# A change to a kernel

A Trainium2 kernel in raw Bass. Each change is traced through the code before it is run; then its result is given, and at the end why.

## The inputs

The reference program's inputs, by name, type and shape:

~~~text
x: float32 [16, 128, 256]
fside_S2_0: float32 [128]
ctx_2048: float32 [16, 128, 256]
L0_attn_W_Q: float32 [16, 256, 128]
L0_attn_b_Q: float32 [16, 128]
L0_attn_W_K: float32 [16, 256, 128]
L0_attn_b_K: float32 [16, 128]
L0_attn_W_V: float32 [16, 256, 128]
L0_attn_b_V: float32 [16, 128]
L0_attn_W_O: float32 [16, 128, 256]
L0_attn_b_O: float32 [256]
L0_xattn_k: float32 [16, 256]
L0_ffn_gate_w: float32 [16, 256]
L0_ffn_expert_gate_up: float32 [16, 352, 256]
L0_ffn_expert_down: float32 [16, 256, 176]
L0_ffn_shared_gate_up: float32 [1408, 256]
L0_ffn_shared_down: float32 [256, 704]
L0_ffn_shared_gate_vec: float32 [1, 256]
~~~

## The kernel

This version passes the check below. Parts that the changes do not touch are left out, as marked.

~~~python
import numpy as np
import concourse.bass as bass
from concourse import mybir
from contextlib import ExitStack
F32 = mybir.dt.float32
F32R = mybir.dt.float32r
ALU = mybir.AluOpType
ACT = mybir.ActivationFunctionType
AX = mybir.AxisListType
BATCH, SEQ, D = 16, 128, 256
HEADS, DH = 16, 128
PAIRS = HEADS // 2
GB = 4
GROUPS = BATCH // GB
GT = GB * SEQ
# ... lines 16 to 19 left out
SCALE = float(DH) ** -0.5
# ... lines 21 to 27 left out
FILTERS = SEQ // RANKS
# ... lines 29 to 34 left out
TOKENS = BATCH * SEQ
# ... lines 36 to 44 left out
TURN_AT = (2, 2, 0, 1, 0, 1)
# ... lines 46 to 52 left out
def decoder(nc, x_in, wqkv_in, bqk_in, bv_in, wo_in, bo_in, trig_in, mask_in, ident_in,
# ... lines 54 to 58 left out
    with ExitStack() as ctx:
# ... lines 60 to 65 left out
        banks = [bank(f"bank{i}") for i in range(8)]
        x = sb("x", [128, BATCH, D])
        ident = sb("ident", [128, 128])
        stats = sb("stats", [128, BATCH, 6])
        mv = sb("mv", [128, BATCH, 2])
        rstd = sb("rstd", [128, BATCH])
        var = sb("var", [128, BATCH])
        newton = sb("newton", [128, BATCH])
# ... lines 74 to 78 left out
        route = sb("route", [128, 3 * EXPERTS + 2 + BATCH * TOPK + YBUFS])
# ... lines 80 to 85 left out
        pick_id = route[:, at:at + BATCH * TOPK].rearrange("p (b k) -> p b k", b=BATCH)
        spare_id = route[:, at + BATCH * TOPK:at + BATCH * TOPK + YBUFS]
# ... lines 88 to 92 left out
        logit = sb("logit", [128, BATCH, LG])
        top = sb("top", [128, BATCH, 8])
# ... lines 95 to 99 left out
        run = sb("run", [128, BATCH + 1, EXPERTS], BF16)
        pos = sb("pos", [128, GB, EXPERTS])
        destf = sb("destf", [128, GB, TOPK])
        dest = sb("dest", [128, BATCH * TOPK], U32)
        expw = sb("expw", [128, BATCH, TOPK + 1])
        wsum = sb("wsum", [128, BATCH])
        weight = sb("weight", [128, BATCH, TOPK])
        share = sb("share", [128, BATCH])
# ... lines 108 to 110 left out
        before = sb("before", [128, EXPERTS])
# ... lines 112 to 120 left out
        trig = sb("trig", [128, 2, GB, SEQ], c=tctx)
# ... lines 122 to 126 left out
        prob = [sb(f"prob{h}", [128, GB, SEQ], c=tctx) for h in range(2)]
        prob_t = [sb(f"prob_t{h}", [128, GB, SEQ], c=tctx) for h in range(2)]
        z_t = [sb(f"z_t{h}", [128, GB, SEQ], c=tctx) for h in range(2)]
# ... lines 130 to 134 left out
        mask = sb("mask", [128, SEQ], c=tctx)
        negmax = sb("negmax", [128, 2, GB], c=tctx)
        total = sb("total", [128, 2, GB], c=tctx)
        rtotal = sb("rtotal", [128, 2, GB], c=tctx)
# ... lines 139 to 142 left out
        score = banks[2:4]
        pt_bank, zt_bank = banks[4], banks[5]
        qk_bank = [proj[0], proj[1], pt_bank, proj[0]]
        v_bank = [proj[1], pt_bank]
# ... lines 147 to 152 left out
        v_t = sb("v_t", [128, CH * GB, SEQ], c=xctx)
# ... lines 154 to 158 left out
        c_t = sb("c_t", [128, CH * GB, SEQ], c=xctx)
        o_t = sb("o_t", [128, CH * GB, SEQ], c=xctx)
# ... lines 161 to 225 left out
        s_ready = sem("s_ready")
        s_taken = sem("s_taken")
        max_ready = sem("max_ready")
        exp_done = sem("exp_done")
        rtotal_ready = sem("rtotal_ready")
# ... lines 231 to 328 left out
        def _(sp):
# ... lines 330 to 336 left out
            def fill(n):
                rows = rows_dram[n * FILL:(n + 1) * FILL, :].rearrange("(n p r) d -> p n r d", p=128, r=4)
                sp.dma_start(rows, zeros[:].unsqueeze(1).to_broadcast([128, FILL // 512, 4, XW])).then_inc(zero_filled, 16)
            n = 0
            for p in range(PAIRS):
# ... lines 342 to 347 left out
                if p == 0:
                    sp.dma_start(bqk[:], bqk_in).then_inc(small_loaded, 16)
                    sp.dma_start(trig[:], trig_in).then_inc(small_loaded, 16)
                    sp.dma_start(mask[:], mask_in).then_inc(small_loaded, 16)
# ... lines 352 to 357 left out
                if p == 1:
# ... lines 359 to 361 left out
                    sp.dma_start(toep[:], bass.AP(tensor=kpad_in.tensor, offset=kpad_in.offset + 1,
                                                  ap=[[1, 128], [SEQ + D, FILTERS], [1, D]])).then_inc(conv_loaded, 16)
# ... lines 364 to 418 left out
            for j in range(BATCH // 2):
# ... lines 420 to 424 left out
            sp.wait_ge(stored, 16 * BATCH // 2)
# ... lines 426 to 428 left out
        def _(pe):
# ... lines 430 to 448 left out
            def token_logits(g, o):
                n = TURN_OF[True][g]
                hi, lo = th[TURN_AT[n]], tl[TURN_AT[n]]
# ... lines 452 to 454 left out
                for b in range(GB):
                    t = slice(b * 128, (b + 1) * 128)
                    last = product3_at(o[:, b * LG:(b + 1) * LG],
                                       [(hi[:, c, t], lo[:, c, t], gate_hi[:, c, :], gate_lo[:, c, :])
                                        for c in range(CH)], b)
                last.then_inc(logit_ready, 1)
            def token_ranks(g, bank):
# ... lines 462 to 470 left out
                if g == GROUPS - 1:
                    last = nc.tensor.matmul(bank[:, 128:128 + EXPERTS], count[:, 1, :], run[:, BATCH, :],
# ... lines 473 to 484 left out
            def transpose_probs(s, h, live):
# ... lines 486 to 490 left out
                for b in range(GB):
                    last = nc.tensor.transpose(pt_bank[:, b * 128:(b + 1) * 128],
                                               prob[h][:, b, :], ident[:])
# ... lines 494 to 527 left out
            def cross_skip(h, j, o):
                pe.wait_ge(skip_loaded, 2 * 16)
                pe.wait_ge(vcs_ready, h + 1)
                nc.tensor.matmul(o[:], same[:], vcs[:, 2 * j:2 * j + 2, :], start=True,
                                 stop=True).then_inc(skip_summed, 1)
# ... lines 533 to 577 left out
            def beside_second(g, p, live):
# ... lines 579 to 582 left out
                if p == 3:
                    cross_skip(h, 0, pt_bank)
                    pe.wait_ge(vt_taken, 2 * g)
                    cross_skip(h, 1, banks[1])
                else:
                    f = 4 * (p - 4)
                    cross_conv(h, f + 2, pt_bank)
# ... lines 590 to 608 left out
            def step(g, p, live, first):
                s = g * PAIRS + p
                if live(1):
                    q = (p - 1) % PAIRS
                    for half in range(2):
                        pe.wait_ge(qk_used, s * 4 - 2 + half)
                        for b in range(2):
                            t = (2 * half + b) * SEQ
                            last = product3(v_bank[half][:, b * 256:(b + 1) * 256],
                                            [(xt_hi[:, c, t:t + SEQ], xt_lo[:, c, t:t + SEQ],
# ... lines 619 to 651 left out
                for h in range(2):
# ... lines 653 to 656 left out
                    if live(1):
# ... lines 658 to 660 left out
                        if live(2):
                            pe.wait_ge(s_taken, s * 2 - 4 + h + 1)
                        for b in range(GB):
                            t = slice(b * SEQ, (b + 1) * SEQ)
                            last = nc.tensor.matmul(score[h][:, t], rot[0][h][:, t], rot[1][h][:, t],
                                                    start=True, stop=True)
                        last.then_inc(s_ready, 1)
# ... lines 668 to 711 left out
            def shared_up(k, i):
                n, q = k * SCH + i, SHARED_AT[k]
                if n == 0:
                    pe.wait_ge(gus_lo_done, 1)
                    pe.wait_ge(s_taken, 2 * PAIRS * GROUPS)
# ... lines 717 to 781 left out
            def conv(lo, hi, skipped=None):
                for f in range(lo, hi):
# ... lines 784 to 794 left out
            for j in range(2):
                pe.wait_ge(vt_taken, 2 * last + j + 1)
                cross_skip(last, j, banks[j])
# ... lines 798 to 868 left out
        def _(act):
# ... lines 870 to 881 left out
            def root(lo, hi):
# ... lines 883 to 885 left out
                nc.scalar.activation(rstd[:, lo:hi], newton[:, lo:hi], ACT.Sqrt).then_inc(rstd_ready, 1)
# ... lines 887 to 900 left out
                    if n == 1 and c == 0:
                        act.wait_ge(logit_ready, 1)
                    if n == 4 and c == 0:
                        act.wait_ge(gate_ready, SCH)
                        act.wait_ge(logit_ready, 3)
                    if n == 5 and c == 0:
                        act.wait_ge(gate_ready, 2 * SCH)
                    nc.scalar.copy(th[TURN_AT[n]][:, c, :], banks[c][:]).then_inc(th_done, 1)
            def beside_first(g, p, live):
                if g == 0 and p >= 4:
                    take_rows(p - 4)
                if g > 0 and p == 1:
                    take_turned(c_t, g - 1, ct_ready, ct_taken)
                if g == 1 and p == 1:
                    act.wait_ge(consts_loaded, 3 * 16)
                    nc.scalar.copy(gate_hi[:], gate[:]).then_inc(gate_hi_done, 1)
                if g > 1 and live(0) and p == 2:
                    tokens_high(g - 2)
                if g > 0 and live(0) and p == 3:
                    take_turned(v_t, g - 1, vt_ready, vt_taken)
            root(0, GB)
            split_hi(0)
            split_hi(1)
# ... lines 924 to 930 stand in the diff
                                                    accum_out=total[:, h, b:b + 1])
                    last.then_inc(exp_done, 1)
                if first and p == 1:
                    root(GB, BATCH)
                for half in range(2):
                    if live(1):
                        act.wait_ge(v_ready, s * 2 - 2 + half + 1)
                        if live(3):
# ... lines 939 to 952 stand in the diff
                beside_first(g, p, live)
                if live(2):
                    for i in range(4):
                        h = i % 2
                        if i < 2:
                            act.wait_ge(pt_ready, s * 2 - 4 + h + 1)
                            if live(3):
                                act.wait_ge(zt_ready, s * 2 - 6 + h + 1)
                            nc.scalar.copy(prob_t[h][:], pt_bank[:].rearrange("p (b n) -> p b n", b=GB)).then_inc(pt_taken, 1)
                        else:
                            act.wait_ge(zt_ready, s * 2 - 4 + h + 1)
# ... lines 964 to 969 stand in the diff
                    root((g - 2) * GB, (g - 1) * GB)
                if p == 2 and 0 < g < GROUPS:
                    root((g - 1) * GB, g * GB)
            attention(step)
            def expert_high(lo, hi):
                for e in range(lo, hi):
                    act.wait_ge(gue_loaded, 4 * 16)
                    if e >= EARLY:
                        act.wait_ge(back_ready, 2 * GROUPS)
                    nc.scalar.copy(gue_hi[:, e], gue_raw[:, e]).then_inc(gue_hi_done, 1)
            def shared_silu(k, i):
                n = k * SCH + i
                act.wait_ge(gate_ready, n + 1)
                if n > 1:
                    act.wait_ge(hm_done, n - 1)
                if i < SCH - 1:
                    nc.scalar.activation(sg[n % 2][:], banks[2 + i % 2][:], ACT.Silu).then_inc(sg_done, 1)
                else:
                    nc.scalar.activation(sg[n % 2][128 - SLAST:128, :], banks[2 + i % 2][0:SLAST, :],
                                         ACT.Silu).then_inc(sg_done, 1)
            act.wait_ge(gus_loaded, 16)
            nc.scalar.copy(gus_hi[:], gus_raw[:]).then_inc(gus_hi_done, 1)
            tokens_high(2)
            root(BATCH - GB, BATCH)
# ... lines 994 to 1005 left out
            root(BATCH - GB, BATCH)
# ... lines 1007 to 1040 left out
                if s < SLOTS:
                    slot_silu(s)
                if s + 2 < SLOTS:
                    slot_high(s + 2)
                if s >= 1:
                    slot_turned_take(s - 1)
            act.wait_ge(ey_taken, SLOTS)
            for i in range(YBUFS):
                act.wait_ge(y_stored[i], 16 * ((SLOTS - i + YBUFS - 1) // YBUFS))
            for i in range(SCH):
                shared_silu(GROUPS - 1, i)
        @block.gpsimd
        def _(pool):
            nc.gpsimd.memset(zeros[:], 0.0).then_inc(zero_ready, 1)
            pool.wait_ge(small_loaded, SMALL)
            for i in range(4):
                nc.gpsimd.tensor_copy(bv_wide[i][:],
                                      bv[:, 4 * i:4 * i + 4].unsqueeze(2).to_broadcast([128, 4, 128])).then_inc(bv_spread, 1)
            pool.wait_ge(bv_spread, 4)
            def core_step(g, p, live, first):
                s = g * PAIRS + p
                for m in range(2):
                    if live(0):
                        pool.wait_ge(qk_used, s * 4 + 2 * m + 2)
# ... lines 1065 to 1071 stand in the diff
                                                ALU.mult).then_inc(prob_ready[0], 1)
                        pool.wait_ge(prob_ready[0], s)
                if p == 5 and live(0):
                    pool.wait_ge(const_ready, 1)
                    pool.wait_ge(xhat_ready, g * GB + GB)
                    xg = x[:, g * GB:(g + 1) * GB, :]
                    nc.gpsimd.tensor_tensor(xg, xg, const[:].unsqueeze(1).to_broadcast([128, GB, D]),
                                            ALU.add).then_inc(const_added, 1)
                    pool.wait_ge(const_added, g + 1)
            def pool_rot(m, s):
                nc.gpsimd.tensor_tensor(rot[m][0][0:64, :], turn[m][0][0:64, :], turn[m][3][0:64, :],
                                        ALU.subtract).then_inc(rot_pool, 1)
                pool.wait_ge(rot_pool, s * 4 + 2 * m + 1)
                nc.gpsimd.tensor_tensor(rot[m][1][64:128, :], turn[m][1][64:128, :], turn[m][2][64:128, :],
                                        ALU.add).then_inc(rot_pool, 1)
                pool.wait_ge(rot_pool, s * 4 + 2 * m + 2)
            def scatter(g, lo, hi):
                pool.wait_ge(dest_ready, g + 1)
                for n in range(lo, hi):
                    at = g * GB * TOPK + n
                    nc.gpsimd.indirect_dma_start(
                        rows_dram, bass.IndirectOffsetOnAxis(ap=dest[:, at:at + 1], axis=0), xh[:, n // TOPK, :], None
                    ).then_inc(scattered[g], 16)
                pool.wait_ge(scattered[g], 16 * hi)
            def cross_skip(h):
                for j in range(2):
                    pool.wait_ge(skip_taken, 2 * h + j + 1)
                    xs = x[:, h * GB + 2 * j:h * GB + 2 * j + 2, :]
                    nc.gpsimd.tensor_tensor(xs, xs, vcs[:, 2 * j:2 * j + 2, :], ALU.add).then_inc(skip_added, 1)
            def cross_kv(h, f):
# ... lines 1102 to 1111 left out
                nc.gpsimd.tensor_tensor(kv[f % 4][:], c_t[:, :, ch].unsqueeze(3).to_broadcast(wide),
                                        v_t[:, :, ch].unsqueeze(2).to_broadcast(wide), ALU.mult).then_inc(kv_ready, 1)
            def step(g, p, live, first):
                core_step(g, p, live, first)
                if g > 0 and live(0) and 2 <= p < PAIRS - 2:
                    if p == 3:
                        cross_skip(g - 1)
# ... lines 1119 to 1122 left out
                        pool.wait_ge(zero_filled, 16 * (ROWS // FILL))
                    scatter(g - 2, 4 * (p - 4), 4 * (p - 3))
            attention(step)
            last = GROUPS - 1
            for f in range(4):
                cross_kv(last, f)
            cross_skip(last)
            for f in range(4, FILTERS):
                cross_kv(last, f)
                if f == 11:
                    scatter(2, 0, 8)
            scatter(2, 8, GB * TOPK)
            for e in range(EARLY):
                pool.wait_ge(gue_hi_done, e + 1)
                nc.gpsimd.tensor_tensor(gue_lo[:, e], gue_raw[:, e], gue_hi[:, e].bitcast(F32),
                                        ALU.subtract).then_inc(gue_lo_early, 1)
            scatter(last, 0, GB * TOPK)
            for s in range(SLOTS):
                pool.wait_ge(id_ready, s + 1)
                pool.wait_ge(ey_taken, s + 1)
                nc.gpsimd.indirect_dma_start(
                    picks_dram, bass.IndirectOffsetOnAxis(ap=pick_at[:, s:s + 1], axis=0), ysb[s % YBUFS][:], None
                ).then_inc(y_stored[s % YBUFS], 16)
        @block.vector
        def _(dve):
            counts = [0]
            rounds = [0]
            def token_stats(lo, hi, early=0):
                k = rounds[0]
                rounds[0] += 1
                done = counts[0]
                for b in range(max(lo, early), hi):
                    if k < 2:
                        dve.wait_ge(x_in_sem[b // GB], 16)
                    nc.vector.bn_stats(stats[:, b, :], x[:, b, :]).then_inc(stats_done, 1)
                for b in range(lo, hi):
                    dve.wait_ge(stats_done, done + b - lo + 1)
                    last = nc.vector.bn_aggr(mv[:, b, :], stats[:, b, :])
                last.then_inc(stats_done, 1)
                counts[0] = done + hi - lo + 1
                dve.wait_ge(stats_done, counts[0])
                r, v, n = rstd[:, lo:hi], var[:, lo:hi], newton[:, lo:hi]
                nc.vector.tensor_scalar(v, mv[:, lo:hi, 1], EPS, None, ALU.add).then_inc(var_ready, 1)
                dve.wait_ge(var_ready, 2 * k + 1)
                nc.vector.reciprocal(n, v).then_inc(var_ready, 1)
                dve.wait_ge(rstd_ready, k + 1)
                nc.vector.tensor_tensor(n, r, r, ALU.mult).then_inc(newton_done, 1)
                dve.wait_ge(newton_done, 4 * k + 1)
                nc.vector.tensor_tensor(n, n, v, ALU.mult).then_inc(newton_done, 1)
                dve.wait_ge(newton_done, 4 * k + 2)
                nc.vector.tensor_scalar(n, n, -0.5, 1.5, ALU.mult, ALU.add).then_inc(newton_done, 1)
                dve.wait_ge(newton_done, 4 * k + 3)
                nc.vector.tensor_tensor(r, r, n, ALU.mult).then_inc(newton_done, 1)
                dve.wait_ge(newton_done, 4 * k + 4)
            def normalise(dst, b, done):
                nc.vector.tensor_scalar(dst, x[:, b, :], mv[:, b, 0:1], rstd[:, b:b + 1],
                                        ALU.subtract, ALU.mult).then_inc(done, 1)
            token_stats(0, GB)
            dve.wait_ge(small_loaded, SMALL)
            def split_lo(n):
                dve.wait_ge(w_hi_done, n + 1)
                at = W_AT[n // CH]
                nc.vector.tensor_tensor(w_lo[:, at, n % CH, :], raw[n % 2][:],
                                        w_hi[:, at, n % CH, :].bitcast(F32), ALU.subtract).then_inc(w_lo_done, 1)
            def step(g, p, live, first):
                s = g * PAIRS + p
                if p == 0 and live(0):
                    for c in range(CH):
                        dve.wait_ge(xt_hi_done, g * 2 + c + 1)
                        nc.vector.tensor_tensor(xt_lo[:, c, :], proj[c][:], xt_hi[:, c, :].bitcast(F32),
                                                ALU.subtract).then_inc(xt_lo_done, 1)
                    if first:
                        split_lo(0)
                        split_lo(1)
                beside(g, p, live)
                if first and p == 1:
                    token_stats(GB, BATCH)
                if first and p < PAIRS - 1:
                    split_lo(2 * p + 2)
                    split_lo(2 * p + 3)
                if p == PAIRS - 1 and g < GROUPS - 1:
# ... lines 1204 to 1209 stand in the diff
                        for i in range(2):
                            dve.wait_ge(qk_ready, s * 4 + 2 * m + i + 1)
                            if i == 0 and live(1):
                                dve.wait_ge(rot_pool, s * 4 - 2 + 2 * m)
                                dve.wait_ge(rot_dve, s * 4 - 2 + 2 * m)
                            last = nc.vector.scalar_tensor_tensor(
                                turn_all[m][:, 2 * i:2 * i + 2, :], qk_bank[2 * m + i][:].unsqueeze(1).to_broadcast([128, 2, GT]),
# ... lines 1217 to 1233 stand in the diff
                        dve.wait_ge(qk_used, s * 4 + 2 * m + 2)
                        if live(1):
# ... lines 1236 to 1248 stand in the diff
                                            ALU.mult).then_inc(prob_ready[1], 1)
                if first and p == 1:
                    dve.wait_ge(const_summed, 1)
                    nc.vector.tensor_tensor(const[:], acc[0][:, 0:D], bo[:], ALU.add).then_inc(const_ready, 1)
            def cross_head(h):
                token_stats(h * GB, (h + 1) * GB)
                if h:
                    dve.wait_ge(vt_ready, 2 * h)
                for b in range(GB):
                    normalise(xn[:, b, :], h * GB + b, xn_ready)
                dve.wait_ge(xn_ready, GB * (h + 1))
                dve.wait_ge(skip_loaded, 2 * 16)
                dve.wait_ge(ctx_loaded, 16 * (h + 1))
                if h:
                    dve.wait_ge(skip_summed, 2 * h)
                    dve.wait_ge(skip_added, 2 * h)
                nc.vector.scalar_tensor_tensor(vcs[:], xn[:], skip[:], ctxg[:], ALU.mult, ALU.mult).then_inc(vcs_ready, 1)
            def cross_skip(h, j, o):
                dve.wait_ge(skip_summed, 2 * h + j + 1)
                b = slice(2 * j, 2 * j + 2)
                nc.vector.tensor_tensor(vcs[:, b, :], o[:].rearrange("p (b n) -> p b n", b=2),
                                        ctxg[:, b, :], ALU.mult).then_inc(skip_taken, 1)
            def cross_mult(h, f, o):
                u = FILTERS * h + f
                wide = [128, CH * GB, RANKS, RANKS]
                ch = slice(f * RANKS, (f + 1) * RANKS)
                dve.wait_ge(y_ready, u + 1)
                if u >= 2:
                    dve.wait_ge(o_ready, u - 1)
                nc.vector.tensor_tensor(zc[f % 2][:], o[:].rearrange("p (n j i) -> p n j i", j=RANKS, i=RANKS),
                                        c_t[:, :, ch].unsqueeze(2).to_broadcast(wide), ALU.mult).then_inc(y_taken, 1)
            def cross_sum(h, f):
# ... lines 1281 to 1284 left out
                nc.vector.tensor_reduce(o_t[:, :, f * RANKS:(f + 1) * RANKS], zc[f % 2][:], AX.X, ALU.add).then_inc(o_ready, 1)
            def cross_add(h):
                dve.wait_ge(skip_added, 2 * (h + 1))
                for j in range(2):
                    dve.wait_ge(back_ready, 2 * h + j + 1)
                    xs = x[:, h * GB + 2 * j:h * GB + 2 * j + 2, :]
                    nc.vector.tensor_tensor(xs, banks[j][:].rearrange("p (b n) -> p b n", b=2), xs,
                                            ALU.add).then_inc(back_added, 1)
# ... lines 1293 to 1307 left out
            def route_choose(g):
# ... lines 1309 to 1320 left out
                stepped(nc.vector.tensor_tensor(
                    h[:], iota.unsqueeze(1).unsqueeze(1).to_broadcast([128, GB, TOPK, EXPERTS]),
                    topf[:, :, 0:TOPK].unsqueeze(3).to_broadcast([128, GB, TOPK, EXPERTS]), ALU.is_equal))
                if g:
                    dve.wait_ge(rank_ready, g)
                with nc.allow_low_precision(reason="sums of four flags, of which one at most is set"):
                    stepped(nc.vector.tensor_reduce(chosen[:], h[:].rearrange("p b k e -> p b e k"), AX.X, ALU.add))
                for b in range(GB):
                    at = g * GB + b
                    last = nc.vector.tensor_tensor(run[:, at + 1, :], run[:, at, :], chosen[:, b, :], ALU.add)
# ... lines 1331 to 1334 left out
            def route_shift(g):
                bs = slice(g * GB, (g + 1) * GB)
                nc.vector.tensor_tensor(expw[:, bs, 0:TOPK], top[:, bs, 0:TOPK],
                                        top[:, bs, 0:1].to_broadcast([128, GB, TOPK]), ALU.subtract)
                nc.vector.tensor_scalar(expw[:, bs, TOPK], logit[:, bs, EXPERTS], -1.0, None, ALU.mult).then_inc(shifted, 1)
            def route_weights(g):
                bs = slice(g * GB, (g + 1) * GB)
                dve.wait_ge(exp_ready, g + 1)
                nc.vector.tensor_reduce(wsum[:, bs], expw[:, bs, 0:TOPK], AX.X, ALU.add)
                nc.vector.tensor_scalar(share[:, bs], expw[:, bs, TOPK], 1.0, None, ALU.add).then_inc(weight_step, 1)
                dve.wait_ge(weight_step, 3 * g + 1)
                nc.vector.reciprocal(wsum[:, bs], wsum[:, bs])
                nc.vector.reciprocal(share[:, bs], share[:, bs]).then_inc(weight_step, 1)
                dve.wait_ge(weight_step, 3 * g + 2)
                nc.vector.tensor_tensor(weight[:, bs], expw[:, bs, 0:TOPK],
                                        wsum[:, bs].unsqueeze(2).to_broadcast([128, GB, TOPK]), ALU.mult).then_inc(weight_step, 1)
                dve.wait_ge(weight_step, 3 * g + 3)
            def route_place(g, bank):
                dve.wait_ge(rank_ready, g + 1)
                nc.vector.tensor_tensor(pos[:], bank[:, 0:GB * EXPERTS].rearrange("p (b e) -> p b e", b=GB),
                                        ebase.unsqueeze(1).to_broadcast([128, GB, EXPERTS]), ALU.add).then_inc(rank_taken, 1)
                dve.wait_ge(rank_taken, g + 1)
                stepped(nc.vector.tensor_tensor(place[:], hit[g % 2][:], pos[:].unsqueeze(2).to_broadcast([128, GB, TOPK, EXPERTS]),
                                                ALU.mult))
                stepped(nc.vector.tensor_reduce(destf[:], place[:], AX.X, ALU.add))
# ... lines 1360 to 1364 left out
            def slot_table():
# ... lines 1366 to 1368 left out
                stepped(nc.vector.tensor_tensor(m, cnt[:].unsqueeze(2).to_broadcast(wide),
                                                tiles128.unsqueeze(1).to_broadcast(wide), ALU.is_gt))
                stepped(nc.vector.tensor_reduce(ntile[:], m, AX.X, ALU.add))
                stepped(nc.vector.tensor_tensor(m, iota.unsqueeze(1).to_broadcast(wide), iota.unsqueeze(2).to_broadcast(wide), ALU.is_le))
                stepped(nc.vector.tensor_tensor(m, m, ntile[:].unsqueeze(1).to_broadcast(wide), ALU.mult))
                stepped(nc.vector.tensor_reduce(ends[:], m, AX.X, ALU.add))
                nc.vector.tensor_scalar(skipped[:], ntile[:], -128.0, float(TOKENS), ALU.mult, ALU.add)
                stepped(nc.vector.tensor_scalar(before[:], ends[:], slot_n, None, ALU.is_le))
                stepped(nc.vector.tensor_tensor(skipped[:], skipped[:], before[:], ALU.mult))
                nc.vector.tensor_reduce(slot[:, 0:1], before[:], AX.X, ALU.add)
                stepped(nc.vector.tensor_reduce(slot[:, 1:2], skipped[:], AX.X, ALU.add))
                nc.vector.tensor_scalar(slot[:, 0:1], slot[:, 0:1], float(EXPERTS - 1), None, ALU.min)
                nc.vector.tensor_scalar(slot[:, 1:2], slot[:, 1:2], slot_row, None, ALU.add).then_inc(slot_ready, 1)
                dve.wait_ge(slot_ready, 1)
                nc.vector.tensor_scalar(diag[:], ident[:], slot[:, 0:1], None, ALU.mult).then_inc(diag_ready, 1)
            def slot_table_take():
                dve.wait_ge(slot_turned, 1)
                dve.wait_ge(spread, 1)
                nc.vector.tensor_copy(table[:], banks[1][0:2, 256:384]).then_inc(table_ready, 1)
                nc.vector.tensor_copy(slot_e[:], banks[1][:, 384:512]).then_inc(spread_taken, 1)
            def shared_mult(k, i):
                n = k * SCH + i
                dve.wait_ge(sg_done, n + 1)
                if n > 1:
                    dve.wait_ge(hm_used, n - 1)
                if i < SCH - 1:
                    dve.wait_ge(upb_ready, k * (SCH - 1) + i + 1)
                    nc.vector.tensor_tensor(hs[n % 2][:], banks[4 + i % 2][:], sg[n % 2][:], ALU.mult).then_inc(hm_done, 1)
                else:
                    h = slice(128 - SLAST, 128)
                    nc.vector.tensor_tensor(hs[n % 2][h, :], banks[2 + i % 2][h, :], sg[n % 2][h, :], ALU.mult).then_inc(hm_done, 1)
            def shared_add(k):
                dve.wait_ge(hm_used, SCH * (k + 1))
                for b in range(GB):
                    t = SHARED_OF[k] * GB + b
                    nc.vector.scalar_tensor_tensor(x[:, t, :], banks[6 + b // 2][:, (b % 2) * D:(b % 2 + 1) * D],
                                                   share[:, t:t + 1], x[:, t, :], ALU.mult, ALU.add).then_inc(acc_added, 1)
            def tokens_normal(g):
                token_stats(g * GB, (g + 1) * GB)
                if g:
                    dve.wait_ge(scattered[g - 1], 16 * GB * TOPK)
                for b in range(GB):
                    normalise(xh[:, b, 0:D], g * GB + b, xh_ready)
            def tokens_again(g):
                if g:
                    dve.wait_ge(tt_ready, CH * 4)
                for b in range(GB):
                    normalise(again[:, b, :], g * GB + b, xs_ready)
            def expert_low(e):
                dve.wait_ge(gue_hi_done, e + 1)
                nc.vector.tensor_tensor(gue_lo[:, e], gue_raw[:, e], gue_hi[:, e].bitcast(F32), ALU.subtract).then_inc(gue_lo_done, 1)
            def beside(g, p, live):
                h = g - 1
                if g == 1 and p == 1:
                    dve.wait_ge(gate_hi_done, 1)
                    nc.vector.tensor_tensor(gate_lo[:], gate[:], gate_hi[:].bitcast(F32), ALU.subtract).then_inc(gate_lo_done, 1)
                    nc.vector.memset(run[:, 0, :], 0.0).then_inc(run_zero, 1)
                    dve.wait_ge(run_zero, 1)
                    dve.wait_ge(consts_loaded, 3 * 16)
                if h > 0 and live(0):
                    if p == 1:
                        tokens_normal(h - 1)
                    if p == 2:
                        tokens_low(h - 1)
                    if p == 3:
                        logits_take(h - 1, zt_bank)
                        route_choose(h - 1)
                        route_shift(h - 1)
                    if p == 4:
                        route_place(h - 1, zt_bank)
                    if p == 5:
                        route_weights(h - 1)
                if g == GROUPS and p == 1:
                    tokens_normal(2)
                    dve.wait_ge(gus_hi_done, 1)
                    nc.vector.tensor_tensor(gus_lo[:], gus_raw[:], gus_hi[:].bitcast(F32), ALU.subtract).then_inc(gus_lo_done, 1)
                    tokens_low(2)
                if p == 0 and h > 0:
                    cross_add(h - 1)
                if p == 2 and h >= 0:
                    for i in range(2):
                        dve.wait_ge(wo_done, g * PAIRS)
                        dve.wait_ge(const_added, g)
                        xs = x[:, h * GB + 2 * i:h * GB + 2 * i + 2, :]
                        nc.vector.tensor_tensor(xs, acc[i][:].rearrange("p (b n) -> p b n", b=2), xs,
                                                ALU.add).then_inc(acc_taken, 1)
                if h < 0 or not live(0):
                    return
# ... lines 1457 to 1471 stand in the diff
                    cross_sum(h, f + 3)
            for b in range(GB):
                normalise(xhat[:, b, :], b, xhat_ready)
            attention(step)
            def conv(lo, hi):
                for f in range(lo, hi):
                    cross_mult(GROUPS - 1, f, banks[f % 2])
                    cross_sum(GROUPS - 1, f)
            last = GROUPS - 1
            dve.wait_ge(acc_taken, 2 * GROUPS)
            cross_head(last)
            logits_take(2, banks[0])
            shared_mult(0, 0)
            cross_skip(last, 0, banks[0])
            cross_skip(last, 1, banks[1])
            conv(0, 2)
            shared_mult(0, 1)
            conv(2, 3)
            route_choose(2)
            route_shift(2)
            shared_mult(0, 2)
            conv(3, 5)
            route_place(2, banks[1])
            conv(5, 6)
            shared_mult(0, 3)
            conv(6, 9)
            tokens_again(0)
            shared_mult(0, 4)
            conv(9, 12)
            tokens_low(3)
            shared_mult(0, 5)
            conv(12, FILTERS)
            route_weights(2)
            shared_mult(1, 0)
            shared_add(0)
            cross_add(last)
            dve.wait_ge(back_added, 2 * GROUPS)
            tokens_normal(last)
            shared_mult(1, 1)
            tokens_again(1)
            shared_mult(1, 2)
            tokens_low(4)
            shared_mult(1, 3)
            logits_take(last, banks[0])
            route_choose(last)
            route_shift(last)
            shared_mult(1, 4)
            route_place(last, banks[1])
            counts_take()
            shared_mult(1, 5)
            tokens_low(5)
            shared_add(1)
            e = EARLY
            for i in range(SCH):
                shared_mult(2, i)
                if i == 0:
                    slot_table()
                if i == 2:
                    slot_table_take()
                    route_weights(last)
                for _ in range(2):
                    if e < EXPERTS:
                        expert_low(e)
                        e += 1
# ... lines 1536 to 1542 left out
            def slot_mult(s):
                dve.wait_ge(es_done, s + 1)
                h = eh[s % 2][:, 0:INTER]
                nc.vector.tensor_tensor(h, banks[2 + s % 2][:, INTER:2 * INTER], h, ALU.mult).then_inc(eh_done, 1)
# ... lines 1547 to 1551 left out
            def slot_ids(s):
                dve.wait_ge(xe_loaded[s % 4], 16 * (s // 4 + 1))
                nc.vector.scalar_tensor_tensor(match[:], xe[s % 4][:, D:D + TOPK], slot_e[:, s:s + 1],
                                               xe[s % 4][:, D + TOPK:XW], ALU.is_equal, ALU.mult).then_inc(matched, 1)
                dve.wait_ge(matched, 2 * s + 1)
                nc.vector.tensor_reduce(found[:], match[:], AX.X, ALU.add).then_inc(matched, 1)
                dve.wait_ge(matched, 2 * s + 2)
                nc.vector.tensor_scalar(pick_at[:, s:s + 1], found[:], FAR, spare_id[:, s % YBUFS:s % YBUFS + 1],
                                        ALU.add, ALU.min).then_inc(id_ready, 1)
# ... lines 1561 to 1577 left out
            def combine(j):
                for k in range(TOPK):
                    for b in (2 * j, 2 * j + 1):
# ... lines 1581 to 1584 left out
                        nc.vector.scalar_tensor_tensor(x[:, b, :], yk[b % 8][:, k, :], weight[:, b, k:k + 1], x[:, b, :],
                                                       ALU.mult, ALU.add).then_inc(comb_done, 1)
# ... lines 1587 to 1595 left out
_INS = ["x", "wqkv", "bqk", "bv", "wo", "bo", "trig", "mask", "ident", "ctx", "skip", "kpad", "same", "turned", "gate",
        "gue", "gus", "down", "downs", "count", "route"]
def layouts(x, fside_S2_0, ctx_2048, L0_attn_W_Q, L0_attn_b_Q, L0_attn_W_K, L0_attn_b_K, L0_attn_W_V, L0_attn_b_V,
# ... lines 1599 to 1607 left out
    freqs = np.outer(np.arange(SEQ, dtype=np.float32),
# ... lines 1609 to 1621 left out
    ids = 1 + (n[:, :, None] * TOPK + 128 * TOPK * np.arange(BATCH)[:, None] + np.arange(TOPK)).reshape(128, -1) - int(FAR)
# ... lines 1623 to 1625 left out
    return {
# ... lines 1627 to 1633 left out
        "mask": np.where(np.tril(np.ones((SEQ, SEQ), bool)), 0.0, MASKED).astype(np.float32),
        "ident": np.eye(128, dtype=np.float32),
        "ctx": a(ctx_2048).transpose(1, 0, 2),
        "skip": a(fside_S2_0).reshape(SEQ, 1),
        "kpad": np.pad(a(L0_xattn_k), ((0, 0), (SEQ, 0))),
# ... lines 1639 to 1648 left out
def kernel(**inputs):
# ... lines 1650 to 1658 left out
    out = nc.dram_tensor("out", (SEQ, BATCH, D), F32, kind="ExternalOutput").ap()
# ... lines 1660 to 1662 left out
~~~

## The check

Each version is built for the chip and then run in the instruction-level simulator with its race detector on. The run must end, and the outputs must be finite and agree with the reference within bounds. A version can fail by a data race, a semaphore race, a deadlock, NaN or inf, wrong values, a read of memory that it has not written, or a refusal by the build. The simulator fills memory that was never written with NaN and refuses most reads of bytes that still belong to an earlier tile.

## Change 1, to the kernel above

~~~diff
--- before.py
+++ after.py
@@ -924,7 +924,7 @@
             def step(g, p, live, first):
                 s = g * PAIRS + p
                 def exps(h):
-                    act.wait_ge(max_ready, s * 2 - 4 + h + 1)
+                    act.wait_ge(max_ready, s * 2 - 2 + h + 1)
                     for b in range(GB):
                         last = nc.scalar.activation(prob[h][:, b, :], prob[h][:, b, :], ACT.Exp,
                                                     bias=negmax[:, h, b:b + 1],
@@ -939,14 +939,10 @@
                             act.wait_ge(zt_ready, s * 2 - 4)
                         nc.scalar.copy(v[(p - 1) % 2][:, 2 * half:2 * half + 2, :],
                                        v_bank[half][:].rearrange("p (b n) -> p b n", b=2)).then_inc(v_taken, 1)
-                    if half == 0 and live(2):
-                        exps(0)
                 if p == 0 and live(0):
                     for c in range(CH):
                         act.wait_ge(xt_ready, g * 2 + c + 1)
                         nc.scalar.copy(xt_hi[:, c, :], proj[c][:]).then_inc(xt_hi_done, 1)
-                if live(2):
-                    exps(1)
                 if first and p < PAIRS - 1:
                     split_hi(2 * p + 2)
                     split_hi(2 * p + 3)
@@ -964,6 +960,9 @@
                             if live(3):
                                 act.wait_ge(wo_done, s - 2)
                             nc.scalar.copy(z_t[h][:], zt_bank[:].rearrange("p (b n) -> p b n", b=GB)).then_inc(zt_taken, 1)
+                if live(1):
+                    exps(0)
+                    exps(1)
                 if p == 3 and g > 1 and live(0):
                     route_exp(g - 2)
                 if p == 1 and g > 1:
@@ -1065,7 +1064,7 @@
                         if live(1):
                             pool.wait_ge(s_ready, s * 2)
                         pool_rot(m, s)
-                    if m == 1 and live(1):
+                    if m == 0 and live(1):
                         pool.wait_ge(rtotal_ready, s * 2 - 1)
                         nc.gpsimd.tensor_tensor(prob[0][:], prob[0][:],
                                                 rtotal[:, 0, :].unsqueeze(2).to_broadcast([128, GB, SEQ]),
@@ -1204,6 +1203,18 @@
                     dve.wait_ge(xt_ready, g * 2 + 2)
                     for b in range(GB):
                         normalise(xhat[:, b, :], (g + 1) * GB + b, xhat_ready)
+                if live(1):
+                    for h in range(2):
+                        dve.wait_ge(s_ready, s * 2 - 2 + h + 1)
+                        nc.vector.scalar_tensor_tensor(
+                            prob[h][:], score[h][:].rearrange("p (b t) -> p b t", b=GB), SCALE,
+                            mask[:].unsqueeze(1).to_broadcast([128, GB, SEQ]), ALU.mult, ALU.add).then_inc(s_taken, 1)
+                        dve.wait_ge(s_taken, s * 2 - 2 + h + 1)
+                        nc.vector.tensor_reduce(negmax[:, h, :], prob[h][:], AX.X, ALU.max, negate=True).then_inc(max_ready, 1)
+                beside_scored(g, p, live)
+                def totals(h):
+                    dve.wait_ge(exp_done, s * 2 - 2 + h + 1)
+                    nc.vector.reciprocal(rtotal[:, h, :], total[:, h, :]).then_inc(rtotal_ready, 1)
                 for m in range(2):
                     t = turn[m]
                     if live(0):
@@ -1217,17 +1228,8 @@
                                 bqk[:, p, 2 * m + i:2 * m + i + 1],
                                 trig[:].rearrange("p a b t -> p a (b t)"), ALU.add, ALU.mult)
                             last.then_inc(qk_used, 1)
-                if live(1):
-                    for h in range(2):
-                        dve.wait_ge(s_ready, s * 2 - 2 + h + 1)
-                        nc.vector.scalar_tensor_tensor(
-                            prob[h][:], score[h][:].rearrange("p (b t) -> p b t", b=GB), SCALE,
-                            mask[:].unsqueeze(1).to_broadcast([128, GB, SEQ]), ALU.mult, ALU.add).then_inc(s_taken, 1)
-                        dve.wait_ge(s_taken, s * 2 - 2 + h + 1)
-                        nc.vector.tensor_reduce(negmax[:, h, :], prob[h][:], AX.X, ALU.max, negate=True).then_inc(max_ready, 1)
-                def totals(h):
-                    dve.wait_ge(exp_done, s * 2 - 2 + h + 1)
-                    nc.vector.reciprocal(rtotal[:, h, :], total[:, h, :]).then_inc(rtotal_ready, 1)
+                    if live(1):
+                        totals(m)
                 for m in range(2):
                     t = turn[m]
                     if live(0):
@@ -1236,13 +1238,10 @@
                             dve.wait_ge(s_ready, s * 2)
                         nc.vector.tensor_tensor(rot[m][1][0:64, :], t[0][64:128, :], t[3][64:128, :],
                                                 ALU.subtract).then_inc(rot_dve, 1)
-                    if m == 0 and live(1):
-                        totals(0)
                     if live(0):
                         nc.vector.tensor_tensor(rot[m][0][64:128, :], t[1][0:64, :], t[2][0:64, :],
                                                 ALU.add).then_inc(rot_dve, 1)
                 if live(1):
-                    totals(1)
                     dve.wait_ge(rtotal_ready, s * 2)
                     nc.vector.tensor_tensor(prob[1][:], prob[1][:],
                                             rtotal[:, 1, :].unsqueeze(2).to_broadcast([128, GB, SEQ]),
@@ -1457,15 +1456,21 @@
                 if p == 2:
                     dve.wait_ge(acc_taken, 2 * g)
                     cross_head(h)
-                if p == 3:
-                    cross_skip(h, 0, pt_bank)
-                    cross_skip(h, 1, banks[1])
                 if p >= 4:
                     f = 4 * (p - 4)
                     cross_mult(h, f, banks[0])
                     cross_mult(h, f + 1, banks[1])
                     cross_sum(h, f)
                     cross_sum(h, f + 1)
+            def beside_scored(g, p, live):
+                h = g - 1
+                if h < 0 or not live(0):
+                    return
+                if p == 3:
+                    cross_skip(h, 0, pt_bank)
+                    cross_skip(h, 1, banks[1])
+                if p >= 4:
+                    f = 4 * (p - 4)
                     cross_mult(h, f + 2, pt_bank)
                     cross_mult(h, f + 3, banks[1])
                     cross_sum(h, f + 2)
~~~

### Trace

1. The diff, hunk by hunk.
 - ACT `exps`: the wait becomes `max_ready, s * 2 - 2 + h + 1`.
 - ACT: `exps(0)` and `exps(1)` leave their `live(2)` places near the top of the step.
 - ACT: both are called under `live(1)` after the `z_t` copies and before `route_exp` and the two `root` calls.
 - Pool: the `prob[0]` multiply moves from `m == 1` to `m == 0`.
 - DVE: the score block (`score`, `prob`, `negmax`, `s_taken`, `max_ready`) moves before the QK loop. `beside_scored` follows it, and then `totals` is defined.
 - DVE: `totals(m)` runs after each m of the QK loop, and the old score block and old totals calls go.
 - DVE `beside`: `cross_skip` and the f+2, f+3 half of the filters go to `beside_scored`, which touches `pt_bank` and `banks[1]`.

2. Count of `max_ready`. At step s the DVE handles pair s-1 and increments twice, so after step s the count is 2s. The new ACT wait at h=0 is 2s-1 and at h=1 is 2s. At s=1 these are 1 and 2, at s=10 they are 19 and 20. Before the change, ACT at step s waited for 2s-3 and 2s-2, which DVE step s-1 had produced. The values match the pair being exponentiated. However, ACT in step s now depends on DVE in the same step s.

3. Does `total` or `negmax` get overwritten too early? ACT writes `total` in step s+1 only after `max_ready` of DVE step s+1. That follows DVE's own `dve.wait_ge(rtotal_ready, s * 2)`, so the reciprocals have finished. `negmax` for step s+1 is written after DVE has waited in `totals` for `exp_done` 2s-1 and 2s. Both are ordered.

4. Pool's move. Step s, m=0: Pool waits `qk_used` s*4+2, runs `pool_rot(0, s)`, and then waits `rtotal_ready` 2s-1. DVE provides that in `totals(0)`, after the two QK instructions of m=0. DVE's m=1 instructions wait only for `rot_pool` s*4-2+2m with m=1, which is 4s, the previous step's total. No cycle arises between Pool and DVE there. `prob_ready[0]` still rises by one per step, so the wait for s holds.

5. Does `totals(0)` between the two m trips block PE? The fourth QK bank is `proj[0]`, and the first QK instruction on DVE has already read that bank. `totals(0)` needs ACT to pass the `pt_bank` and `zt_bank` copies of step s, which need PE's transposes and products. PE's order of those against the QK products stands in left-out lines, so this point stays unsettled. The same holds for whether `s_ready` covers the transposes that read `prob[h]` before DVE overwrites it.

6. What else on ACT lies behind the moved `exps`? The step now ends as follows: `exps(0)`, `exps(1)`, `route_exp` at p=3, `root((g - 2) * GB, (g - 1) * GB)` under `if p == 1 and g > 1`, and `root((g - 1) * GB, g * GB)` under `if p == 2 and 0 < g < GROUPS`. Each `root` ends in `.then_inc(rstd_ready, 1)`. Both root calls now stand behind a wait on the current DVE step. Question: does DVE need either root before it raises `max_ready` in that step?

7. DVE order in step s: `beside(g, p, live)` comes first, and after the split and normalise parts comes the score block. In `beside`, at p=2 with h = g-1 >= 0, stands `cross_head(h)`, whose first line is `token_stats(h * GB, (h + 1) * GB)`. That function contains `dve.wait_ge(rstd_ready, k + 1)`. The `cross_head` call was left in `beside`; only the p=3 work and the second filter half moved to `beside_scored`.

8. Counts by hand.
 - `token_stats` rounds: k=0 is `token_stats(0, GB)`, k=1 is `token_stats(GB, BATCH)` at first, p=1, and k=2 is `cross_head(0)` at g=1, p=2. At g=1, p=1 the `tokens_normal` call needs h > 0 and does not run.
 - `rstd_ready` from ACT: 1 from `root(0, GB)`, and 2 from `root(GB, BATCH)` under `if first and p == 1`, which stands ahead of the new `exps`, so step 1 is safe.
 - The third printed root is the one at g=1, p=2, s=10, placed after `exps`. The p=1 root needs g > 1. The third round pairs exactly with this root.

9. Step s=10 as the machine meets it.
 - DVE, in `beside`: it issues the statistics and the reciprocal (`var_ready` 6), and then stops at `dve.wait_ge(rstd_ready, 3)`. The count is 2.
 - ACT, in step 10: it makes its copies, enters `exps(0)`, and stops at `act.wait_ge(max_ready, 19)`. DVE's steps 1 to 9 gave 18.
 - `max_ready` 19 is incremented by the `tensor_reduce` of DVE's score block in step 10, behind the blocked `cross_head`.
 - `rstd_ready` 3 is incremented by the ACT instruction behind the blocked `exps`.
 
 Each engine's stream runs in its own order, and the Trainium skill's architecture page says the engines meet only through semaphores. Nothing else increments either count in these lines. The cycle is closed.

10. Was it open before the change? The old `exps` in ACT step 10 waited for 17 and 18, both given by DVE step 9, so ACT reached the root while DVE waited in `cross_head`. The change removed that one-step slack.

11. Remaining places. At g=2, p=1, `tokens_normal(0)` in `beside` needs the p=1 root, also behind `exps`, which is a second instance of the same cycle. `route_exp` at p=3 sits behind `exps`, but DVE reads its result at p=5, so that one has slack. `beside_scored` runs on DVE before QK and waits on PE's `skip_summed` and `y_ready`; its PE neighbours are partly unseen. The operands of the moved instructions are unchanged.

12. Weighing. The cycle at s=10 depends on program order and counts, not on timing, so it is certain once that step is reached. The points of step 5 are only possible and rest on unseen lines. The forecast is a hang: DVE waits for `rstd_ready` 3 and ACT for `max_ready` 19, and PE and Pool then run dry.

Verdict before the run: it deadlocks (chance of passing: 3 in 100).

### Result

The version deadlocked.

~~~text
DeadlockException: Deadlock detected!
simulate(): machine quiescent with 61 timeline(s) still parked — deadlock:
  core 0 I-10857: parked on SemWait { wait: SyncWait { sync_type: semaphore, id: 132, ant_name: Some("max_ready"), wait_mode: sem_ge_imm, wait_value: Some(19), wait_reg: None }, receive_overhead_ns: 8 }
  core 0 I-12563: parked on SemWait { wait: SyncWait { sync_type: semaphore, id: 125, ant_name: Some("qk_used"), wait_mode: sem_ge_imm, wait_value: Some(42), wait_reg: None }, receive_overhead_ns: 8 }
  core 0 I-14176: parked on SemWait { wait: SyncWait { sync_type: semaphore, id: 118, ant_name: Some("rstd_ready"), wait_mode: sem_ge_imm, wait_value: Some(3), wait_reg: None }, receive_overhead_ns: 7 }
[cut]
~~~

## Trying a fix

Step 9 of the trace found it: in step 10 I-10857 is ACT's `exps(0)` at `max_ready` 19, I-14176 is DVE's `token_stats` at `rstd_ready` 3, and I-12563 is Pool's `qk_used` 42 behind DVE. Both `root` calls, step 11's p=1 case included, must precede `exps`.

~~~diff
--- before.py
+++ after.py
@@ -961,4 +961,8 @@
                                 act.wait_ge(wo_done, s - 2)
                             nc.scalar.copy(z_t[h][:], zt_bank[:].rearrange("p (b n) -> p b n", b=GB)).then_inc(zt_taken, 1)
+                if p == 1 and g > 1:
+                    root((g - 2) * GB, (g - 1) * GB)
+                if p == 2 and 0 < g < GROUPS:
+                    root((g - 1) * GB, g * GB)
                 if live(1):
                     exps(0)
@@ -966,8 +970,4 @@
                 if p == 3 and g > 1 and live(0):
                     route_exp(g - 2)
-                if p == 1 and g > 1:
-                    root((g - 2) * GB, (g - 1) * GB)
-                if p == 2 and 0 < g < GROUPS:
-                    root((g - 1) * GB, g * GB)
             attention(step)
             def expert_high(lo, hi):
~~~

DVE raises `var_ready` in `beside`, ahead of its score block, so ACT can finish either root and then wait for `max_ready`. The order of the roots and every count stay. The main risk is a second fault first reached at p=3 or later: `beside_scored` now waits behind `s_ready`, and PE's order around `pt_bank` stands partly in left-out lines. Steps 2 to 9 ran through the moved `exps` and `totals`, which favours a pass. Chance of passing: 77 in 100.

The patched version passed the check.

The pass confirms that the cycle is gone and that the check finds no second fault behind it; the patched version was not run on a chip. The patch cures the fault: neither `root` call stands behind the wait for `max_ready` of the same step any more. The waits inside `root` stand in left-out lines; that they need only `var_ready`, which DVE raises before its score block, is inferred, and the pass fits it. "Must precede `exps`" is too strong: DVE's `rstd_ready` wait could instead follow the score block. `exps` now starts after a root in those steps; the rest of the change stays.

## Why change 1 failed

An engine may wait for a product of the other's current step only if nothing behind that wait is needed to make it. This follows from in-order streams. Before the change, `exps` waited for DVE's previous step, so either root could be reached. A chip would hang too (not run); the Trainium skill's page on debugging hangs names unsatisfiable semaphore waits as a cause.

The trace in hindsight. The forecast before the run was right. Step 9 decided it, on the counts of steps 2 and 8.

Step 4 is false in "wait only for `rot_pool`": the m=1 instructions also wait for `rot_dve` 4s and for `qk_ready`. Step 7 is false in "`beside(g, p, live)` comes first": at p=0 the `xt_lo` subtractions and, in the first group, two `split_lo` calls precede it. Neither touches s=10.

Step 11's second instance at g=2, p=1 is real by the code, though the failing run never reached it; the patched version removes it by moving that root as well. Step 5's doubts rested on left-out lines. The failing run did not settle them; the patched version keeps that order of `totals(0)` and of the score block, and it passed.

To carry over. When a wait is tightened from the previous step's product to the current step's, or moved ahead of other work on its engine, list every increment that stands behind it on that engine. Check whether the producing engine needs any of them, directly or through another engine, before it makes the awaited product.
